# A change to a kernel

A Trainium2 kernel in raw Bass. Each change is traced through the code before it is run; then its result is given, and at the end why.

## The inputs

From the reference program:

~~~python
kernel_name = 'mk_vit_tower_postln_d1_tok_img256_r4_887709'
~~~

The reference program's inputs, by name, type and shape:

~~~text
x: float32 [4, 64, 128, 64]
L0_tok_W: float32 [64, 1152]
L0_attn_Wq: float32 [64, 64]
L0_attn_bq: float32 [64]
L0_attn_Wk: float32 [64, 64]
L0_attn_bk: float32 [64]
L0_attn_Wv: float32 [64, 64]
L0_attn_bv: float32 [64]
L0_ffn_Wq_pk: float32 [64, 512]
L0_ffn_pk_keys: float32 [2, 64, 8, 32]
L0_ffn_Wq: float32 [64, 512]
L0_ffn_keys_table: float32 [32768, 64]
L0_ffn_values_table: float32 [32768, 64]
L0_ffn_Wo: float32 [512, 64]
~~~

## The kernel

This version passes the check below. Parts that the changes do not touch are left out, as marked.

~~~python
from contextlib import ExitStack
import concourse.bass as bass
from concourse import mybir
F32, F16, BF16, U32 = mybir.dt.float32, mybir.dt.float16, mybir.dt.bfloat16, mybir.dt.uint32
ALU = mybir.AluOpType
ACT = mybir.ActivationFunctionType
AX_X = mybir.AxisListType.X
B, C, T, V = 4, 64, 128, 64
PATCH, STRIDE = 16, 8
N = T // STRIDE
S = V * N
P = 128
TPB = S // P
TILES = B * TPB
VT = P // N
D = 64
FREQS = PATCH // 2 + 1
H, NK, TOPK, DK = 8, 64, 16, 32
NKV = NK * NK
KV = 2 * D
SCALE = D ** -0.5
EPS = 1e-5
NEWTON = 3
NORM_STEPS = 4 + 3 * NEWTON
FRONT_STEPS = 3 + NORM_STEPS
ROUTE_STEPS = 17
NEG = -1e30
LOW = -3e38
SLOTS = 3
DENSE = 2
GH = H - DENSE
CHUNKS = NKV // P
PAIRS = CHUNKS // 2
PAIRS_AT = {3: (0, 4), 4: (4, 10), 5: (10, PAIRS)}
DENSE_STEPS = 11
GROUP = 4
LANES = 4
BLOCKS = [(0, 1, 16), (1, 1, 8), (2, 2, 5), (4, 4, 3), (8, 8, 1)]
CAND = sum(nr * nc_ for _, nr, nc_ in BLOCKS)
PLACES = -(-CAND // 8) * 8
MID = NKV // 2
def build(nc, x, w_tok, w_qkv, w_pk, keys, w_q, table, w_o, dft, ident_d, mask_d, iota_d, rank_d, select_d, hbase_d, out):
    with ExitStack() as ctx:
        def sb(name, shape, dt=F32):
            return ctx.enter_context(nc.sbuf_tensor(name, shape, dt))
        def ps(name, shape):
            return ctx.enter_context(nc.psum_tensor(name, shape, F32))
        def sem(name):
            return ctx.enter_context(nc.semaphore(name))
        ident = sb("ident", [P, P])
        identb = sb("identb", [P, P], BF16)
        mask = sb("mask", [P, S - P + S], BF16)
# ... lines 53 to 63 left out
        v1 = sb("v1", [P, TPB, D])
        kT = sb("kT", [D, H, S])
        vs = sb("vs", [P, TPB, H, D])
        xin = sb("xin", [P, T * VT])
        hT = sb("hT", [D + 1, P])
# ... lines 69 to 97 left out
        G = sb("G", [P, SLOTS, TOPK, KV])
        dense = sb("dense", [P, DENSE, CHUNKS, KV])
        wtok = dense[0:4 * FREQS].rearrange("p g c d -> p (g c) d")
        inv_sum = sb("inv_sum", [P, DENSE])
        zerob = sb("zerob", [P, DENSE * KV], BF16)
        dense_sum = sb("dense_sum", [P, DENSE * KV])
        stack = sb("stack", [P, DENSE, 2 * NK])
        picks = sb("picks", [P, DENSE, 2 * NK])
# ... lines 106 to 113 left out
        kvn = [sb(f"kvn_{i}", [P, KV]) for i in range(2)]
        qT = sb("qT", [D, H, P])
# ... lines 116 to 119 left out
        on = sb("on", [P, H * D])
        oT = sb("oT", [P, 4, P])
        col2 = [sb(f"col2_{i}", [P, 4]) for i in range(2)]
# ... lines 123 to 125 left out
        psS = ps("psS", [P, S])
        psT = ps("psT", [P, S])
        psA = ps("psA", [P, S])
        psO = ps("psO", [P, 512])
        psF = ps("psF", [D, P])
# ... lines 131 to 157 left out
        kv_summed = sem("kv_summed")
        v_ready = sem("v_ready")
        kT_done = sem("kT_done")
        kT_ready = sem("kT_ready")
        qT_done = sem("qT_done")
        qT_ready = sem("qT_ready")
        s2_done = sem("s2_done")
        max2_ready = sem("max2_ready")
        p2_ready = sem("p2_ready")
        p2T_done = sem("p2T_done")
        p2T_ready = sem("p2T_ready")
        pv2_done = sem("pv2_done")
        o_ready = sem("o_ready")
# ... lines 171 to 180 left out
        mix_step = sem("mix_step")
        scores_step = sem("scores_step")
# ... lines 183 to 192 left out
        pair_summed = sem("pair_summed")
        sums_taken = sem("sums_taken")
# ... lines 195 to 204 left out
        block = ctx.enter_context(nc.Block())
        def tile_in_batch(t):
            return t % TPB
        def own(engine):
            engine.sem_inc(own_waits, 1)
        @block.sync
        def _(sp):
            def load_x(t):
                src = x[bass.ds(t, 1)].rearrange("o c s v -> (o c) s v")
                view = xin[:].rearrange("p (s v) -> p s v", v=VT)
                sp.dma_start(view[0:C], src).then_inc(x_loaded, 16)
                sp.dma_start(view[C:P, 0:T - STRIDE], src[:, STRIDE:T]).then_inc(x_loaded, 16)
                sp.dma_start(view[C:P, T - STRIDE:T],
                             src[:, T - 1:T].broadcast_to([C, STRIDE, VT])).then_inc(x_loaded, 16)
# ... lines 219 to 231 left out
            def store(t):
                sp.wait_ge(y_ready, t + 1)
                own(sp)
                sp.dma_start(out[bass.ds(t, 1)].rearrange("o p d -> (o p) d"), yo[:]).then_inc(stored, 16)
                sp.wait_ge(stored, 16 * t + 16)
                sp.sem_inc(yo_free, 1)
# ... lines 238 to 245 left out
        def _(pool):
            nc.gpsimd.memset(vs[:], 0.0)
            nc.gpsimd.memset(kT[:], 0.0).then_inc(zeroed, 1)
            def gathers(t, first):
                for h in range(GH):
                    if h % GROUP == 0:
                        pool.wait_ge(routed, 2 * t + h // GROUP + 1)
                    if not (first and h < SLOTS):
                        pool.wait_ge(rows_used, GH * t + h - SLOTS + 1)
                    own(pool)
                    for k in range(TOPK):
                        pool.indirect_dma_start(
                            G[:, h % SLOTS, k, :], None, table,
                            bass.IndirectOffsetOnAxis(idx[:, h, k:k + 1], 0),
                        ).then_inc(gathered[h % SLOTS], 16)
# ... lines 261 to 264 left out
        def _(pe):
            def scores_T(probs, done):
                for j in range(TPB):
                    last = pe.transpose(psT[:, j * P:(j + 1) * P], probs[:, j * P:(j + 1) * P], ident[:])
                last.then_inc(done, 1)
            def masked_scores(t, dst, q, k, done):
                for i in range(2):
                    cols = dst[:, i * 512:(i + 1) * 512]
                    at = (TPB - 1) * P + i * 512 - tile_in_batch(t) * P
                    pe.matmul(cols, q, k[:, i * 512:(i + 1) * 512], start=True, stop=False)
                    last = pe.matmul(cols, identb[:], mask[:, bass.ds(at, 512)], start=False, stop=True)
                last.then_inc(done, 1)
            pe.wait_ge(c_loaded, 16 * (2 + len(consts)))
            for o in range(D):
                pe.matmul(psS[:, o * STRIDE:(o + 1) * STRIDE], wtok[:, o, :], dftm[:], start=True, stop=True)
# ... lines 280 to 282 left out
            pe.wait_ge(prep_act, 1)
            def front_tokens(t):
                pe.wait_ge(x_loaded, 48 * t + 48)
                xv = xin[:].rearrange("p (n s v) -> p s v n", s=STRIDE, v=VT)
                for s in range(STRIDE):
                    last = pe.matmul(psA[0:D, 0:P], weff[:, s, :], xv[:, s], start=(s == 0), stop=(s == STRIDE - 1))
                last.then_inc(tok_done, 1)
                pe.wait_ge(hT_ready, t + 1)
                pe.matmul(psA[0:D, 128:256], wqkv[:, 0, :], hT[:], start=True, stop=True)
                pe.matmul(psA[0:D, 256:384], wqkv[:, 1, :], hT[:], start=True, stop=True)
                pe.matmul(psA[:, 384:448], hT[:], wqkv[:, 2, :], start=True, stop=True)
                pe.transpose(psA[:, 448:512], hT[0:D, :], ident[0:D, 0:D]).then_inc(proj_done, 1)
            def front_attention(t):
                pe.wait_ge(qkv_ready, t + 1)
                masked_scores(t, psA, q1T[:], k1T[:], s1_done)
                pe.wait_ge(p1_ready, t + 1)
                scores_T(prob1, p1T_done)
                pe.wait_ge(p1T_ready, t + 1)
                for j in range(TPB):
                    last = pe.matmul(psA[:, 0:D], pT1[:, j * P:(j + 1) * P], v1[:, j, :],
                                     start=(j == 0), stop=(j == TPB - 1))
                last.then_inc(pv1_done, 1)
            def front_scores(t):
                pe.wait_ge(x1_ready, t + 1)
                own(pe)
                pe.transpose(psA[0:D, 128:256], x1[:], ident[:]).then_inc(x1T_done, 1)
                pe.wait_ge(x1T_ready, t + 1)
                for j in range(2):
                    last = pe.matmul(psA[:, j * 512:(j + 1) * 512], x1T[:], msim[:, j * 512:(j + 1) * 512],
                                     start=True, stop=True)
                last.then_inc(sims_done, 1)
                pe.wait_ge(sims_ready, t + 1)
            def queries(t):
                for h in range(H):
                    last = pe.matmul(psT[0:D, h * P:(h + 1) * P], wffq[:, h * D:(h + 1) * D], x1T[:],
                                     start=True, stop=True)
                last.then_inc(qT_done, 1)
                pe.wait_ge(qT_ready, t + 1)
            def dense_turn(t):
                pe.wait_ge(picks_ready, t + 1)
                for g in range(DENSE):
                    pe.transpose(psT[:, g * P:(g + 1) * P], stack[:, g, :], ident[:])
                    last = pe.transpose(psT[:, (DENSE + g) * P:(DENSE + g + 1) * P], picks[:, g, :], ident[:])
                last.then_inc(picksT_done, 1)
                pe.wait_ge(picksT_ready, t + 1)
            def dense_pairs(t, h, first_tile):
                first, end = PAIRS_AT[h]
                half = DENSE * P
                def score(q):
                    n = PAIRS * t + q
                    if not (first_tile and q == 0):
                        pe.wait_ge(exp_ready, n)
                        pe.wait_ge(wT_ready, n)
                    for c in range(2):
                        rows = select[:, 2 * q + c, :]
                        for i in range(3):
                            pe.matmul(psA[:, c * half:(c + 1) * half], rows, parts[i][:], start=(i == 0), stop=(i == 2))
                        last = pe.matmul(psA[:, (2 + c) * half:(3 + c) * half], rows, picksT[:], start=True, stop=True)
                    last.then_inc(pair_scored, 1)
                if first == 0:
                    pe.wait_ge(parts_ready, t + 1)
                    if first_tile:
                        pe.wait_ge(dense_loaded, 16 * DENSE)
                pe.wait_ge(o_ready, H * t + h - 1)
                score(first)
                pe.matmul(psO[:, 256:512], identb[:], zerob[:], start=True, stop=False)
                for q in range(first, end):
                    if q + 1 < end:
                        score(q + 1)
                    pe.wait_ge(wT_ready, PAIRS * t + q + 1)
                    for c in range(2):
                        for g in range(DENSE):
                            at = (DENSE * c + g) * P
                            last = pe.matmul(psO[:, 256 + g * KV:256 + (g + 1) * KV], wT[:, q % 2, at:at + P],
                                             dense[:, g, 2 * q + c, :],
                                             start=False, stop=False)
                    if q == end - 1:
                        last = pe.matmul(psO[:, 256:512], identb[:], zerob[:], start=False, stop=True)
                    last.then_inc(pair_summed, 1)
            def slot(new, old, first_tile=False):
                if old:
                    t, h = old
                    pe.wait_ge(p2_ready, H * t + h + 1)
                    scores_T(prob, p2T_done)
                    pe.wait_ge(p2T_ready, H * t + h + 1)
                    if not (first_tile and h == 0):
                        pe.wait_ge(o_ready, H * t + h)
                    if h in PAIRS_AT:
                        pe.wait_ge(sums_taken, len(PAIRS_AT) * t + list(PAIRS_AT).index(h) + 1)
                    for j in range(TPB):
                        last = pe.matmul(psO[:, h % 2 * D:(h % 2 + 1) * D], pT[:, j * P:(j + 1) * P], vs[:, j, h, :],
                                         start=(j == 0), stop=(j == TPB - 1))
                    last.then_inc(pv2_done, 1)
                if new:
                    t, h = new
                    pe.wait_ge(kv_summed, H * t + h + 1)
                    own(pe)
                    pe.transpose(psF[:], kvn[h % 2][:, 0:D], ident[:]).then_inc(kT_done, 1)
                    pe.wait_ge(kT_ready, H * t + h + 1)
                    pe.wait_ge(v_ready, H * t + h + 1)
                    masked_scores(t, psS, qT[:, h, :], kT[:, h, :], s2_done)
            def back(t):
                pe.wait_ge(o_ready, H * t + H)
                for c in range(4):
                    last = pe.transpose(psT[:, c * P:(c + 1) * P], on[:, c * P:(c + 1) * P], ident[:])
                last.then_inc(oT_done, 1)
                pe.wait_ge(oT_ready, t + 1)
                for c in range(4):
                    last = pe.matmul(psO[:, 2 * D:3 * D], oT[:, c, :], wo[:, c, :], start=(c == 0), stop=(c == 3))
                last.then_inc(wo_done, 1)
            def tile(t, first_tile=False, last_tile=False):
                for h in range(H):
                    slot((t, h), (t, h - 1) if h else None if first_tile else (t - 1, H - 1), first_tile)
                    if h == 1 and not first_tile:
                        back(t - 1)
                    if h == 3:
                        dense_turn(t)
                    if not last_tile:
                        if h == 1:
                            front_tokens(t + 1)
                        if h == 2:
                            front_attention(t + 1)
                        if h == 3:
                            front_scores(t + 1)
                        if h == 7:
                            queries(t + 1)
                    if h in PAIRS_AT:
                        dense_pairs(t, h, first_tile)
            front_tokens(0)
            front_attention(0)
            front_scores(0)
            queries(0)
            tile(0, first_tile=True)
            with pe.Fori(1, TILES - 1) as t:
                tile(t)
            tile(TILES - 1, last_tile=True)
            slot(None, (TILES - 1, H - 1))
            back(TILES - 1)
        @block.scalar
        def _(act):
            act.wait_ge(prep_pe, 1)
            nc.scalar.copy(weff[:].rearrange("p s o -> p o s"), psS[:, 0:512].rearrange("p (o s) -> p o s", s=STRIDE))
            nc.scalar.copy(msim[:], psT[0:D, :])
            act.wait_ge(zeroed, 4)
            nc.scalar.copy(mask[:, 0:S], prob1[:])
            nc.scalar.copy(mask[:, S:], pT1[:, 0:S - P])
            nc.scalar.copy(select[:].rearrange("p c m -> p (c m)"), onehots[:].rearrange("p g c k -> p (g c k)"))
            nc.scalar.copy(identb[:], ident[:]).then_inc(prep_act, 1)
            def front_tokens(t):
                j = tile_in_batch(t)
                act.wait_ge(tok_done, t + 1)
                nc.scalar.copy(hT[0:D, :], psA[0:D, 0:P]).then_inc(hT_ready, 1)
                act.wait_ge(proj_done, t + 1)
                nc.scalar.mul(q1T[:], psA[0:D, 128:256], SCALE)
                nc.scalar.copy(k1T[:, bass.ds(j * P, P)], psA[0:D, 256:384])
                nc.scalar.copy(v1[:, bass.ds(j, 1), :].rearrange("p o d -> p (o d)"), psA[:, 384:448])
                nc.scalar.copy(hn[:], psA[:, 448:512]).then_inc(qkv_ready, 1)
            def front_attention(t):
                act.wait_ge(max1_ready, t + 1)
                nc.scalar.activation(prob1[:], psA[:], ACT.Exp, bias=col[:, 1:2], accum_out=col[:, 2:3]).then_inc(p1_ready, 1)
                act.wait_ge(p1T_done, t + 1)
                nc.scalar.copy(pT1[:], psT[:]).then_inc(p1T_ready, 1)
            def front_scores(t):
                act.wait_ge(x1T_done, t + 1)
                nc.scalar.copy(x1T[:], psA[0:D, 128:256]).then_inc(x1T_ready, 1)
                act.wait_ge(sims_done, t + 1)
                nc.scalar.copy(sims[:].rearrange("p a h k -> p (a h k)"), psA[:]).then_inc(sims_ready, 1)
            def route_keys(t, r):
                act.wait_ge(cc_ready, 2 * t + r + 1)
                nc.scalar.copy(ccm[:, :, 0:CAND, :], cc[:, :, :, None].broadcast_to([P, GROUP, CAND, TOPK])).then_inc(ccm_ready, 1)
            def route_pairs(t, r):
                act.wait_ge(fd_ready, 2 * t + r + 1)
                nc.scalar.activation(fe[:], fd[:], ACT.Exp).then_inc(fe_ready, 1)
            def queries(t):
                act.wait_ge(qT_done, t + 1)
                nc.scalar.mul(qT[:].rearrange("p h q -> p (h q)"), psT[0:D, :], SCALE).then_inc(qT_ready, 1)
            def slot(new, old):
                if old:
                    t, h = old
                    c = col2[h % 2]
                    act.wait_ge(max2_ready, H * t + h + 1)
                    nc.scalar.activation(prob[:], psS[:], ACT.Exp, bias=c[:, 1:2], accum_out=c[:, 2:3]).then_inc(p2_ready, 1)
                    act.wait_ge(p2T_done, H * t + h + 1)
                    nc.scalar.copy(pT[:], psT[:]).then_inc(p2T_ready, 1)
                if new:
                    t, h = new
                    act.wait_ge(kv_summed, H * t + h + 1)
                    nc.scalar.copy(vs[:, bass.ds(tile_in_batch(t), 1), h, :].rearrange("p o d -> p (o d)"),
                                   kvn[h % 2][:, D:KV]).then_inc(v_ready, 1)
                    act.wait_ge(kT_done, H * t + h + 1)
                    nc.scalar.copy(kT[:, h, bass.ds(tile_in_batch(t) * P, P)], psF[:]).then_inc(kT_ready, 1)
            def dense_turn(t):
                act.wait_ge(picksT_done, t + 1)
                nc.scalar.copy(stackT[:], psT[:, 0:DENSE * P])
                nc.scalar.copy(parts[0][:], psT[:, 0:DENSE * P])
                nc.scalar.copy(picksT[:], psT[:, DENSE * P:2 * DENSE * P]).then_inc(picksT_ready, 1)
            def dense_pairs(t, h):
                for q in range(*PAIRS_AT[h]):
                    act.wait_ge(pair_scored, PAIRS * t + q + 1)
                    nc.scalar.activation(expT[:, q % 2, :], psA[:, 0:2 * DENSE * P], ACT.Exp).then_inc(exp_ready, 1)
            def back(t):
                act.wait_ge(oT_done, t + 1)
                nc.scalar.copy(oT[:].rearrange("p c q -> p (c q)"), psT[:, 0:512]).then_inc(oT_ready, 1)
            def tile(t, first_tile=False, last_tile=False):
                for h in range(H):
                    slot((t, h), (t, h - 1) if h else None if first_tile else (t - 1, H - 1))
                    if h == 0:
                        route_pairs(t, 1)
                    if h == 1 and not first_tile:
                        back(t - 1)
                    if h == 3:
                        dense_turn(t)
                    if not last_tile:
                        if h == 1:
                            front_tokens(t + 1)
                        if h == 2:
                            front_attention(t + 1)
                        if h == 3:
                            front_scores(t + 1)
                    if h in PAIRS_AT:
                        dense_pairs(t, h)
                    if not last_tile:
                        if h == 4 or h == 7:
                            route_keys(t + 1, 0 if h == 4 else 1)
                        if h == 5:
                            route_pairs(t + 1, 0)
                        if h == 7:
                            queries(t + 1)
            front_tokens(0)
            front_attention(0)
            front_scores(0)
            queries(0)
            route_keys(0, 0)
            route_pairs(0, 0)
            route_keys(0, 1)
            tile(0, first_tile=True)
            with act.Fori(1, TILES - 1) as t:
                tile(t)
            tile(TILES - 1, last_tile=True)
            slot(None, (TILES - 1, H - 1))
            back(TILES - 1)
        @block.vector
        def _(dve):
            def steps(s, per_call, call, first=0, last=None):
                k = [first]
                def link(ins):
                    k[0] += 1
                    assert k[0] <= per_call
                    ins.then_inc(s, 1)
                    dve.wait_ge(s, per_call * call + k[0])
                    return ins
                def closed():
                    assert k[0] == (per_call if last is None else last), k
                return link, closed
            nc.vector.memset(wtok, 0.0).then_inc(wtok_zeroed, 1)
            nc.vector.memset(k1T[:], 0.0).then_inc(zeroed, 1)
# ... lines 539 to 542 left out
            def norm(link, y, c, dst):
                link(nc.vector.bn_stats(c[:, 4:10], y[:]))
                own(dve)
                link(nc.vector.bn_aggr(c[:, 10:12], c[:, 4:10]))
                v, y0, t = c[:, 13:14], c[:, 12:13], c[:, 14:15]
                link(nc.vector.tensor_scalar(v, c[:, 11:12], EPS, None, ALU.add))
                link(nc.vector.tensor_scalar(y0.bitcast(U32), v.bitcast(U32), -0.5, float(0x5F3759DF), ALU.mult, ALU.add))
                for _ in range(NEWTON):
                    link(nc.vector.scalar_tensor_tensor(out=t, in0=v, scalar=y0, in1=y0, op0=ALU.mult, op1=ALU.mult))
                    link(nc.vector.tensor_scalar(t, t, -0.5, 1.5, ALU.mult, ALU.add))
                    link(nc.vector.tensor_scalar(y0, y0, t, None, ALU.mult))
                return nc.vector.tensor_scalar(dst[:], y[:], c[:, 10:11], c[:, 12:13], ALU.subtract, ALU.mult)
            def row_max(link, scores, c):
                link(nc.vector.tensor_reduce(c[:, 0:1], scores[:], AX_X, ALU.max))
                return nc.vector.tensor_scalar(c[:, 1:2], c[:, 0:1], -1.0, None, ALU.mult)
            def front_attention(t):
                link, closed = steps(front_step, FRONT_STEPS, t, 0, 1)
                dve.wait_ge(s1_done, t + 1)
                row_max(link, psA, col).then_inc(max1_ready, 1)
                closed()
            def front_scores(t):
                link, closed = steps(front_step, FRONT_STEPS, t, 1)
                dve.wait_ge(p1_ready, t + 1)
                link(nc.vector.reciprocal(col[:, 3:4], col[:, 2:3]))
                dve.wait_ge(pv1_done, t + 1)
                link(nc.vector.scalar_tensor_tensor(out=y1[:], in0=psA[:, 0:D], scalar=col[:, 3:4], in1=hn[:],
                                                    op0=ALU.mult, op1=ALU.add))
                norm(link, y1, col, x1).then_inc(x1_ready, 1)
                closed()
            rows = [(a, g) for a in range(2) for g in range(GROUP)]
            def route_keys(t, r):
                link, closed = steps(route_step, ROUTE_STEPS, 2 * t + r, 0, 6)
                if r == 0:
                    dve.wait_ge(sims_ready, t + 1)
                    own(dve)
                for a, g in rows:
                    last = nc.vector.max(rs[:, a, g, 0:8], sims[:, a, GROUP * r + g, :])
                link(last)
                own(dve)
                for a, g in rows:
                    nc.vector.max_index(ri[:, a, g, 0:8], rs[:, a, g, 0:8], sims[:, a, GROUP * r + g, :])
                for a, g in rows:
                    last = nc.vector.match_replace(rest[:, a, g, :], rs[:, a, g, 0:8], sims[:, a, GROUP * r + g, :], LOW)
                link(last)
                own(dve)
                for a, g in rows:
                    last = nc.vector.max(rs[:, a, g, 8:16], rest[:, a, g, :])
                link(last)
                own(dve)
                for a, g in rows:
                    last = nc.vector.max_index(ri[:, a, g, 8:16], rs[:, a, g, 8:16], rest[:, a, g, :])
                link(last)
                link(nc.vector.tensor_scalar(code1[:], ri[:, 1], float(NK), float(-MID), ALU.mult, ALU.add))
                def pairs(dst, row, column):
                    at = 0
                    for r0, nr, n_c in BLOCKS:
                        shape = [P, GROUP, nr, n_c]
                        ins = nc.vector.tensor_tensor(
                            dst[:, :, at:at + nr * n_c].rearrange("p g (r c) -> p g r c", c=n_c),
                            row[:, :, r0:r0 + nr, None].broadcast_to(shape),
                            column[:, :, None, 0:n_c].broadcast_to(shape), ALU.add)
                        at += nr * n_c
                    return ins
                pairs(cc, ri[:, 0], code1[:]).then_inc(cc_ready, 1)
                link(pairs(cs, rs[:, 0], rs[:, 1]))
                closed()
            def route_pairs(t, r):
                link, closed = steps(route_step, ROUTE_STEPS, 2 * t + r, 6, 11)
                own(dve)
                for g in range(GROUP):
                    last = nc.vector.max(fs[:, g, 0:8], cs[:, g, :])
                link(last)
                own(dve)
                for g in range(GROUP):
                    nc.vector.max_index(pos[:, g, 0:8], fs[:, g, 0:8], cs[:, g, :])
                for g in range(GROUP):
                    last = nc.vector.match_replace(cs2[:, g, :], fs[:, g, 0:8], cs[:, g, :], LOW)
                link(last)
                own(dve)
                for g in range(GROUP):
                    last = nc.vector.max(fs[:, g, 8:16], cs2[:, g, :])
                link(last)
                nc.vector.tensor_tensor(fd[:], fs[:], fs[:, :, 0:1].broadcast_to([P, GROUP, TOPK]),
                                        ALU.subtract).then_inc(fd_ready, 1)
                for g in range(GROUP):
                    last = nc.vector.max_index(pos[:, g, 8:16], fs[:, g, 8:16], cs2[:, g, :])
                link(last)
                link(nc.vector.tensor_copy(posh[:], pos[:]))
                closed()
            def route_rows(t, r):
                link, closed = steps(route_step, ROUTE_STEPS, 2 * t + r, 11)
                n_g = GROUP - DENSE * r
                heads = slice(GROUP * r, GROUP * r + n_g)
                shape = [P, GROUP, PLACES, TOPK]
                link(nc.vector.tensor_tensor(eq, posh[:, :, None, :].broadcast_to(shape),
                                             iota[:, None, 0:PLACES, :].broadcast_to(shape), ALU.is_equal))
                dve.wait_ge(ccm_ready, 2 * t + r + 1)
                link(nc.vector.tensor_tensor(eq, eq, ccm[:], ALU.mult))
                dve.wait_ge(fe_ready, 2 * t + r + 1)
                nc.vector.tensor_reduce(fsum[:, 0, :], fe[:], AX_X, ALU.add)
                n = PLACES
                for _ in range(3):
                    n //= 2
                    link(nc.vector.tensor_tensor(eq[:, :, 0:n, :], eq[:, :, 0:n, :], eq[:, :, n:2 * n, :], ALU.add))
                nc.vector.reciprocal(fsum[:, 1, :], fsum[:, 0, :])
                link(nc.vector.tensor_reduce(picked[:], eq[:, :, 0:n, :].rearrange("p g c k -> p g k c"), AX_X, ALU.add))
                if r == 1:
                    nc.vector.tensor_copy(inv_sum[:], fsum[:, 1, n_g:GROUP])
                nc.vector.tensor_tensor(wgt[:, heads, :], fe[:, 0:n_g], fsum[:, 1, 0:n_g, None].broadcast_to([P, n_g, TOPK]),
                                        ALU.mult)
                nc.vector.tensor_tensor(idx[:, heads, :], picked[:, 0:n_g], hbase[:, heads, :], ALU.add).then_inc(routed, 1)
                closed()
            def dense_picks(t):
                link, closed = steps(dense_step, DENSE_STEPS, t, 0, 9)
                g0 = GROUP - DENSE
                link(nc.vector.tensor_scalar(digit[:], picked[:, g0:], 1.0 / NK, MID / NK - (NK - 1) / (2 * NK),
                                             ALU.mult, ALU.add))
                link(nc.vector.tensor_scalar(digit[:], digit[:], 12582912.0, None, ALU.add))
                nc.vector.tensor_copy(pick_keys[:, 1], ri[:, 0, g0:])
                link(nc.vector.tensor_scalar(pick_keys[:, 0], digit[:], -12582912.0, None, ALU.add))
                for b in range(2):
                    shape = [P, DENSE, NK]
                    nc.vector.tensor_tensor(stack[:, :, b * NK:(b + 1) * NK], sims[:, 1 - b, GH:H, :],
                                            rs[:, 1 - b, g0:, 0:1].broadcast_to(shape), ALU.subtract)
                shape = [P, 2 * DENSE, NK, TOPK]
                keys_of = pick_keys[:].rearrange("p b g k -> p (b g) k")
                link(nc.vector.tensor_tensor(onehots[:], keys_of[:, :, None, :].broadcast_to(shape),
                                             iota[:, None, :, :].broadcast_to(shape), ALU.is_equal))
                ranks = onehots[:, DENSE:2 * DENSE]
                link(nc.vector.tensor_tensor(ranks, ranks, rank_code[:, None, None, :].broadcast_to([P, DENSE, NK, TOPK]),
                                             ALU.mult))
                n = TOPK
                for _ in range(3):
                    n //= 2
                    link(nc.vector.tensor_tensor(onehots[:, :, :, 0:n], onehots[:, :, :, 0:n], onehots[:, :, :, n:2 * n],
                                                 ALU.add))
                for b in range(2):
                    of = onehots[:, b * DENSE:(b + 1) * DENSE]
                    last = nc.vector.tensor_tensor(picks[:, :, b * NK:(b + 1) * NK], of[:, :, :, 0], of[:, :, :, 1], ALU.add)
                link(last)
                dve.sem_inc(picks_ready, 1)
                closed()
            def dense_parts(t):
                link, closed = steps(dense_step, DENSE_STEPS, t, 9)
                dve.wait_ge(picksT_ready, t + 1)
                link(nc.vector.tensor_tensor(stackT[:], stackT[:], parts[0][:], ALU.subtract))
                link(nc.vector.tensor_copy(parts[1][:], stackT[:]))
                nc.vector.tensor_tensor(parts[2][:], stackT[:], parts[1][:], ALU.subtract).then_inc(parts_ready, 1)
                closed()
            def dense_pairs(t, h, first_tile):
                for q in range(*PAIRS_AT[h]):
                    n = PAIRS * t + q
                    dve.wait_ge(exp_ready, n + 1)
                    if not (first_tile and q < 2):
                        dve.wait_ge(pair_summed, n - 1)
                    nc.vector.scalar_tensor_tensor(out=wT[:, q % 2, :], in0=psA[:, 2 * DENSE * P:4 * DENSE * P],
                                                   scalar=TOPK + 0.5, in1=expT[:, q % 2, :],
                                                   op0=ALU.is_gt, op1=ALU.mult).then_inc(wT_ready, 1)
                first, end = PAIRS_AT[h]
                dve.wait_ge(pair_summed, PAIRS * t + end)
                sums = psO[:, 256:512]
                if first == 0:
                    nc.vector.tensor_copy(dense_sum[:], sums).then_inc(sums_taken, 1)
                else:
                    nc.vector.tensor_tensor(dense_sum[:], dense_sum[:], sums, ALU.add).then_inc(sums_taken, 1)
            def slot(new, old, older, meanwhile=None, first_tile=False):
                if old:
                    t, h = old
                    link, closed = steps(scores_step, 1, H * t + h)
                    dve.wait_ge(s2_done, H * t + h + 1)
                    row_max(link, psS, col2[h % 2]).then_inc(max2_ready, 1)
                    closed()
                if older:
                    t, h = older
                    c = col2[h % 2]
                    link, closed = steps(mix_step, 1, H * t + h)
                    dve.wait_ge(p2_ready, H * t + h + 1)
                    link(nc.vector.reciprocal(c[:, 3:4], c[:, 2:3]))
                    dve.wait_ge(pv2_done, H * t + h + 1)
                    nc.vector.tensor_scalar(on[:, h * D:(h + 1) * D], psO[:, h % 2 * D:(h % 2 + 1) * D], c[:, 3:4], None,
                                            ALU.mult).then_inc(o_ready, 1)
                    closed()
                if new and new[1] >= GH:
                    t, h = new
                    g = h - GH
                    dve.wait_ge(v_ready, H * t + h - 1)
                    dve.wait_ge(kT_done, H * t + h - 1)
                    nc.vector.tensor_scalar(kvn[h % 2][:], dense_sum[:, g * KV:(g + 1) * KV], inv_sum[:, g:g + 1],
                                            None, ALU.mult).then_inc(kv_summed, 1)
                elif new:
                    t, h = new
                    dve.wait_ge(routed, 2 * t + h // GROUP + 1)
                    dve.wait_ge(gathered[h % SLOTS], 16 * TOPK * (GH // SLOTS * t + h // SLOTS + 1))
                    link, closed = steps(sum_step, TOPK // LANES + 1, GH * t + h)
                    for k in range(TOPK):
                        row, w, to = G[:, h % SLOTS, k, :], wgt[:, h, k:k + 1], part[:, k % LANES, :]
                        if k < LANES:
                            last = nc.vector.tensor_scalar(to, row, w, None, ALU.mult)
                        else:
                            last = nc.vector.scalar_tensor_tensor(out=to, in0=row, scalar=w, in1=to,
                                                                  op0=ALU.mult, op1=ALU.add)
                        if k % LANES == LANES - 1:
                            link(last)
                    dve.sem_inc(rows_used, 1)
                    link(nc.vector.tensor_tensor(part[:, 0:2, :], part[:, 0:2, :], part[:, 2:4, :], ALU.add))
                    if not (first_tile and h < 2):
                        dve.wait_ge(v_ready, H * t + h - 1)
                        dve.wait_ge(kT_done, H * t + h - 1)
                    nc.vector.tensor_tensor(kvn[h % 2][:], part[:, 0, :], part[:, 1, :], ALU.add).then_inc(kv_summed, 1)
                    closed()
                if meanwhile:
                    meanwhile()
            def back(t):
                link, closed = steps(back_step, 1 + NORM_STEPS, t)
                dve.wait_ge(wo_done, t + 1)
                link(nc.vector.tensor_tensor(y2[:], psO[:, 2 * D:3 * D], x1c[:], ALU.add))
                dve.wait_ge(yo_free, t + 1)
                norm(link, y2, colb, yo).then_inc(y_ready, 1)
                closed()
            def tile(t, first_tile=False, last_tile=False):
                for h in range(H):
                    meanwhile = {0: lambda: route_pairs(t, 1), 1: lambda: route_rows(t, 1)}
                    if not last_tile:
                        meanwhile[5] = lambda: route_pairs(t + 1, 0)
                        meanwhile[6] = lambda: route_rows(t + 1, 0)
                        meanwhile[7] = lambda: route_keys(t + 1, 1)
                    slot((t, h), (t, h - 1) if h else None if first_tile else (t - 1, H - 1),
                         (t, h - 2) if h > 1 else None if first_tile else (t - 1, H - 2 + h), meanwhile.get(h), first_tile)
                    if h == 1 and not first_tile:
                        back(t - 1)
                    if h == 1:
                        dve.wait_ge(x1_ready, t + 1)
                        nc.vector.tensor_copy(x1c[:], x1[:])
                    if not last_tile:
                        if h == 2:
                            front_attention(t + 1)
                        if h == 3:
                            front_scores(t + 1)
                    if h == 2:
                        dense_picks(t)
                    if h == 3:
                        dense_parts(t)
                    if h in PAIRS_AT:
                        dense_pairs(t, h, first_tile)
                    if h == 4 and not last_tile:
                        route_keys(t + 1, 0)
            dve.wait_ge(c_loaded, 16 * (2 + len(consts)))
            front_attention(0)
            front_scores(0)
            route_keys(0, 0)
            route_pairs(0, 0)
            route_rows(0, 0)
            route_keys(0, 1)
            tile(0, first_tile=True)
            with dve.Fori(1, TILES - 1) as t:
                tile(t)
            tile(TILES - 1, last_tile=True)
            slot(None, (TILES - 1, H - 1), (TILES - 1, H - 2))
            slot(None, None, (TILES - 1, H - 1))
            back(TILES - 1)
def shape_constants():
    import numpy as np
    f = np.arange(FREQS)[:, None]
    rows = []
    for half in range(2):
        angle = 2 * np.pi * f * (np.arange(STRIDE)[None, :] + STRIDE * half) / PATCH
        rows += [np.cos(angle) / np.sqrt(PATCH), -np.sin(angle) / np.sqrt(PATCH)]
    dft = np.concatenate(rows, 0).astype(np.float32)
    ident = np.eye(P, dtype=np.float32)
    strip = np.where(np.arange(2 * S - P)[None, :] <= S - P + np.arange(P)[:, None], 0.0, NEG).astype(np.float32)
    iota = np.broadcast_to(np.arange(NK)[None, :, None], (P, NK, TOPK)).reshape(P, -1).astype(np.float16)
# ... lines 814 to 817 left out
    select = np.concatenate([row // NK == digit, row % NK == digit], 0).astype(np.float16)
    return dft, ident, strip, iota, ranks, select, hbase
def kernel(x, L0_tok_W, L0_attn_Wq, L0_attn_bq, L0_attn_Wk, L0_attn_bk, L0_attn_Wv, L0_attn_bv,
           L0_ffn_Wq_pk, L0_ffn_pk_keys, L0_ffn_Wq, L0_ffn_keys_table, L0_ffn_values_table, L0_ffn_Wo):
    import numpy as np
    import concourse.bacc as bacc
    from concourse.bass_utils import run_bass_kernel_spmd
    dft, ident, strip, iota, ranks, select, hbase = shape_constants()
    a = np.ascontiguousarray
    qkv = np.stack([np.concatenate([np.asarray(w), np.asarray(b)[None, :]], 0) for w, b in
                    ((L0_attn_Wq, L0_attn_bq), (L0_attn_Wk, L0_attn_bk), (L0_attn_Wv, L0_attn_bv))], 1)
    arrays = {
# ... lines 830 to 836 left out
        "w_o": a(L0_ffn_Wo),
        "dft": dft, "ident_d": ident, "mask_d": strip, "iota_d": iota, "rank_d": ranks,
        "select_d": select, "hbase_d": hbase,
    }
    nc = bacc.Bacc("TRN2", target_bir_lowering=False, num_devices=1)
    aps = {n: nc.dram_tensor(n, v.shape, mybir.dt.from_np(v.dtype), kind="ExternalInput").ap()
           for n, v in arrays.items()}
    out = nc.dram_tensor("out", (TILES, P, D), F32, kind="ExternalOutput").ap()
# ... lines 845 to 848 left out
~~~

## The check

Each version is built for the chip and then run in the instruction-level simulator with its race detector on. The run must end, and the outputs must be finite and agree with the reference within bounds. A version can fail by a data race, a semaphore race, a deadlock, NaN or inf, wrong values, a read of memory that it has not written, or a refusal by the build. The simulator fills memory that was never written with NaN and refuses most reads of bytes that still belong to an earlier tile.

## Change 1, to the kernel above

~~~diff
--- before.py
+++ after.py
@@ -31,7 +31,7 @@
 GH = H - DENSE
 CHUNKS = NKV // P
 PAIRS = CHUNKS // 2
-PAIRS_AT = {3: (0, 4), 4: (4, 10), 5: (10, PAIRS)}
+PAIRS_AT = {2: (0, 4), 3: (4, 8), 4: (8, 12), 5: (12, PAIRS)}
 DENSE_STEPS = 11
 GROUP = 4
 LANES = 4
@@ -360,10 +360,21 @@
                         last = pe.matmul(psO[:, 256:512], identb[:], zerob[:], start=False, stop=True)
                     last.then_inc(pair_summed, 1)
             def slot(new, old, first_tile=False):
+                if new:
+                    t, h = new
+                    pe.wait_ge(kv_summed, H * t + h + 1)
+                    own(pe)
+                    pe.transpose(psF[:], kvn[h % 2][:, 0:D], ident[:]).then_inc(kT_done, 1)
                 if old:
                     t, h = old
                     pe.wait_ge(p2_ready, H * t + h + 1)
                     scores_T(prob, p2T_done)
+                if new:
+                    t, h = new
+                    pe.wait_ge(kT_ready, H * t + h + 1)
+                    masked_scores(t, psS, qT[:, h, :], kT[:, h, :], s2_done)
+                if old:
+                    t, h = old
                     pe.wait_ge(p2T_ready, H * t + h + 1)
                     if not (first_tile and h == 0):
                         pe.wait_ge(o_ready, H * t + h)
@@ -373,14 +384,6 @@
                         last = pe.matmul(psO[:, h % 2 * D:(h % 2 + 1) * D], pT[:, j * P:(j + 1) * P], vs[:, j, h, :],
                                          start=(j == 0), stop=(j == TPB - 1))
                     last.then_inc(pv2_done, 1)
-                if new:
-                    t, h = new
-                    pe.wait_ge(kv_summed, H * t + h + 1)
-                    own(pe)
-                    pe.transpose(psF[:], kvn[h % 2][:, 0:D], ident[:]).then_inc(kT_done, 1)
-                    pe.wait_ge(kT_ready, H * t + h + 1)
-                    pe.wait_ge(v_ready, H * t + h + 1)
-                    masked_scores(t, psS, qT[:, h, :], kT[:, h, :], s2_done)
             def back(t):
                 pe.wait_ge(o_ready, H * t + H)
                 for c in range(4):
@@ -393,21 +396,20 @@
             def tile(t, first_tile=False, last_tile=False):
                 for h in range(H):
                     slot((t, h), (t, h - 1) if h else None if first_tile else (t - 1, H - 1), first_tile)
-                    if h == 1 and not first_tile:
-                        back(t - 1)
-                    if h == 3:
+                    if h == 0 and not last_tile:
+                        front_tokens(t + 1)
+                    if h == 1:
+                        if not first_tile:
+                            back(t - 1)
+                        if not last_tile:
+                            front_attention(t + 1)
                         dense_turn(t)
-                    if not last_tile:
-                        if h == 1:
-                            front_tokens(t + 1)
-                        if h == 2:
-                            front_attention(t + 1)
-                        if h == 3:
-                            front_scores(t + 1)
-                        if h == 7:
-                            queries(t + 1)
+                    if h == 2 and not last_tile:
+                        front_scores(t + 1)
                     if h in PAIRS_AT:
                         dense_pairs(t, h, first_tile)
+                    if h == 7 and not last_tile:
+                        queries(t + 1)
             front_tokens(0)
             front_attention(0)
             front_scores(0)
@@ -457,6 +459,13 @@
                 act.wait_ge(qT_done, t + 1)
                 nc.scalar.mul(qT[:].rearrange("p h q -> p (h q)"), psT[0:D, :], SCALE).then_inc(qT_ready, 1)
             def slot(new, old):
+                if new:
+                    t, h = new
+                    act.wait_ge(kv_summed, H * t + h + 1)
+                    nc.scalar.copy(vs[:, bass.ds(tile_in_batch(t), 1), h, :].rearrange("p o d -> p (o d)"),
+                                   kvn[h % 2][:, D:KV]).then_inc(v_ready, 1)
+                    act.wait_ge(kT_done, H * t + h + 1)
+                    nc.scalar.copy(kT[:, h, bass.ds(tile_in_batch(t) * P, P)], psF[:]).then_inc(kT_ready, 1)
                 if old:
                     t, h = old
                     c = col2[h % 2]
@@ -464,13 +473,6 @@
                     nc.scalar.activation(prob[:], psS[:], ACT.Exp, bias=c[:, 1:2], accum_out=c[:, 2:3]).then_inc(p2_ready, 1)
                     act.wait_ge(p2T_done, H * t + h + 1)
                     nc.scalar.copy(pT[:], psT[:]).then_inc(p2T_ready, 1)
-                if new:
-                    t, h = new
-                    act.wait_ge(kv_summed, H * t + h + 1)
-                    nc.scalar.copy(vs[:, bass.ds(tile_in_batch(t), 1), h, :].rearrange("p o d -> p (o d)"),
-                                   kvn[h % 2][:, D:KV]).then_inc(v_ready, 1)
-                    act.wait_ge(kT_done, H * t + h + 1)
-                    nc.scalar.copy(kT[:, h, bass.ds(tile_in_batch(t) * P, P)], psF[:]).then_inc(kT_ready, 1)
             def dense_turn(t):
                 act.wait_ge(picksT_done, t + 1)
                 nc.scalar.copy(stackT[:], psT[:, 0:DENSE * P])
@@ -486,26 +488,23 @@
             def tile(t, first_tile=False, last_tile=False):
                 for h in range(H):
                     slot((t, h), (t, h - 1) if h else None if first_tile else (t - 1, H - 1))
-                    if h == 0:
-                        route_pairs(t, 1)
-                    if h == 1 and not first_tile:
-                        back(t - 1)
-                    if h == 3:
+                    if h == 0 and not last_tile:
+                        front_tokens(t + 1)
+                    if h == 1:
+                        if not first_tile:
+                            back(t - 1)
+                        if not last_tile:
+                            front_attention(t + 1)
                         dense_turn(t)
-                    if not last_tile:
-                        if h == 1:
-                            front_tokens(t + 1)
-                        if h == 2:
-                            front_attention(t + 1)
-                        if h == 3:
-                            front_scores(t + 1)
+                    if h == 2 and not last_tile:
+                        front_scores(t + 1)
                     if h in PAIRS_AT:
                         dense_pairs(t, h)
                     if not last_tile:
+                        if h == 3 or h == 6:
+                            route_keys(t + 1, h // 3 - 1)
                         if h == 4 or h == 7:
-                            route_keys(t + 1, 0 if h == 4 else 1)
-                        if h == 5:
-                            route_pairs(t + 1, 0)
+                            route_pairs(t + 1, h // 3 - 1)
                         if h == 7:
                             queries(t + 1)
             front_tokens(0)
@@ -515,6 +514,7 @@
             route_keys(0, 0)
             route_pairs(0, 0)
             route_keys(0, 1)
+            route_pairs(0, 1)
             tile(0, first_tile=True)
             with act.Fori(1, TILES - 1) as t:
                 tile(t)
@@ -705,23 +705,7 @@
                     nc.vector.tensor_copy(dense_sum[:], sums).then_inc(sums_taken, 1)
                 else:
                     nc.vector.tensor_tensor(dense_sum[:], dense_sum[:], sums, ALU.add).then_inc(sums_taken, 1)
-            def slot(new, old, older, meanwhile=None, first_tile=False):
-                if old:
-                    t, h = old
-                    link, closed = steps(scores_step, 1, H * t + h)
-                    dve.wait_ge(s2_done, H * t + h + 1)
-                    row_max(link, psS, col2[h % 2]).then_inc(max2_ready, 1)
-                    closed()
-                if older:
-                    t, h = older
-                    c = col2[h % 2]
-                    link, closed = steps(mix_step, 1, H * t + h)
-                    dve.wait_ge(p2_ready, H * t + h + 1)
-                    link(nc.vector.reciprocal(c[:, 3:4], c[:, 2:3]))
-                    dve.wait_ge(pv2_done, H * t + h + 1)
-                    nc.vector.tensor_scalar(on[:, h * D:(h + 1) * D], psO[:, h % 2 * D:(h % 2 + 1) * D], c[:, 3:4], None,
-                                            ALU.mult).then_inc(o_ready, 1)
-                    closed()
+            def slot(new, old, older, first_tile=False):
                 if new and new[1] >= GH:
                     t, h = new
                     g = h - GH
@@ -750,8 +734,22 @@
                         dve.wait_ge(kT_done, H * t + h - 1)
                     nc.vector.tensor_tensor(kvn[h % 2][:], part[:, 0, :], part[:, 1, :], ALU.add).then_inc(kv_summed, 1)
                     closed()
-                if meanwhile:
-                    meanwhile()
+                if old:
+                    t, h = old
+                    link, closed = steps(scores_step, 1, H * t + h)
+                    dve.wait_ge(s2_done, H * t + h + 1)
+                    row_max(link, psS, col2[h % 2]).then_inc(max2_ready, 1)
+                    closed()
+                if older:
+                    t, h = older
+                    c = col2[h % 2]
+                    link, closed = steps(mix_step, 1, H * t + h)
+                    dve.wait_ge(p2_ready, H * t + h + 1)
+                    link(nc.vector.reciprocal(c[:, 3:4], c[:, 2:3]))
+                    dve.wait_ge(pv2_done, H * t + h + 1)
+                    nc.vector.tensor_scalar(on[:, h * D:(h + 1) * D], psO[:, h % 2 * D:(h % 2 + 1) * D], c[:, 3:4], None,
+                                            ALU.mult).then_inc(o_ready, 1)
+                    closed()
             def back(t):
                 link, closed = steps(back_step, 1 + NORM_STEPS, t)
                 dve.wait_ge(wo_done, t + 1)
@@ -761,31 +759,28 @@
                 closed()
             def tile(t, first_tile=False, last_tile=False):
                 for h in range(H):
-                    meanwhile = {0: lambda: route_pairs(t, 1), 1: lambda: route_rows(t, 1)}
-                    if not last_tile:
-                        meanwhile[5] = lambda: route_pairs(t + 1, 0)
-                        meanwhile[6] = lambda: route_rows(t + 1, 0)
-                        meanwhile[7] = lambda: route_keys(t + 1, 1)
                     slot((t, h), (t, h - 1) if h else None if first_tile else (t - 1, H - 1),
-                         (t, h - 2) if h > 1 else None if first_tile else (t - 1, H - 2 + h), meanwhile.get(h), first_tile)
-                    if h == 1 and not first_tile:
-                        back(t - 1)
+                         (t, h - 2) if h > 1 else None if first_tile else (t - 1, H - 2 + h), first_tile)
+                    if h == 0:
+                        dense_picks(t)
                     if h == 1:
+                        if not first_tile:
+                            back(t - 1)
                         dve.wait_ge(x1_ready, t + 1)
                         nc.vector.tensor_copy(x1c[:], x1[:])
-                    if not last_tile:
-                        if h == 2:
+                        if not last_tile:
                             front_attention(t + 1)
-                        if h == 3:
-                            front_scores(t + 1)
-                    if h == 2:
-                        dense_picks(t)
-                    if h == 3:
                         dense_parts(t)
+                    if h == 2 and not last_tile:
+                        front_scores(t + 1)
                     if h in PAIRS_AT:
                         dense_pairs(t, h, first_tile)
-                    if h == 4 and not last_tile:
-                        route_keys(t + 1, 0)
+                    if not last_tile:
+                        if h == 3 or h == 6:
+                            route_keys(t + 1, h // 3 - 1)
+                        if h == 4 or h == 7:
+                            route_pairs(t + 1, h // 3 - 1)
+                            route_rows(t + 1, h // 3 - 1)
             dve.wait_ge(c_loaded, 16 * (2 + len(consts)))
             front_attention(0)
             front_scores(0)
@@ -793,6 +788,8 @@
             route_pairs(0, 0)
             route_rows(0, 0)
             route_keys(0, 1)
+            route_pairs(0, 1)
+            route_rows(0, 1)
             tile(0, first_tile=True)
             with dve.Fori(1, TILES - 1) as t:
                 tile(t)
~~~

### Trace

1. The hunks in order.
- `PAIRS_AT` becomes {2:(0,4), 3:(4,8), 4:(8,12), 5:(12,16)}. It drives psA, psO[256:512], wT, expT, pair_scored, pair_summed and sums_taken.
- PE `slot`: kvn transpose first (psF), then scores_T(prob), then masked_scores (psS), then the PV matmul (psO). The v_ready wait is gone.
- PE `tile`: front_tokens at h=0; back, front_attention and dense_turn at h=1; front_scores at h=2.
- ACT `slot`: the vs and kT copies move ahead of Exp and pT.
- ACT `tile` and prologue: the same moves, route_keys at h=3 and 6, route_pairs at h=4 and 7, and route_pairs(0,1) up front.
- DVE `slot`: kvn is produced first, then row_max of h-1, then the mix of h-2. `meanwhile` is gone.
- DVE `tile` and prologue: dense_picks at h=0, dense_parts at h=1, routing at h=3, 4, 6 and 7, and route_pairs/route_rows(0,1) up front.

2. `PAIRS_AT`. CHUNKS = 4096/128 = 32 and PAIRS = 16, so the ranges cover 0 to 15 exactly. PV for an old h in 2..5 waits `sums_taken >= 4*t + index + 1`, and DVE increments it once per entry, so four per tile. At h=2, dense_pairs waits `o_ready >= 8t+1`, the mix of head 0, which DVE does in slot 2 before its own dense_pairs. The psO group opens after that and closes at q == end-1, with no other psO matmul inside. The next PV waits for sums_taken. No bank overlap appears here.

3. PE `slot`, psS and psT. Does masked_scores for h overwrite psS while Exp of h-1 reads it? PE passed `p2_ready, H*t+h+1` for the old head before it, and row_max preceded Exp through max2_ready. It closes. scores_T fills psT; the pT copy is acknowledged by p2T_ready before back, queries or dense_turn use psT.

4. The removed `pe.wait_ge(v_ready, ...)`. Who orders the vs write of head h before PV reads it in slot h+1? ACT does the vs copy in slot h and the pT copy in slot h+1, and PE waits p2T_ready of head h. The Trainium skill describes ScalarE's queue as strict FIFO, and the ACT front_tokens block likewise signals a run of copies through its last one. The vs copy is far ahead in that queue, and DVE's max2_ready chain also runs through kT_ready of the same head, which ACT issues after the vs copy. This one closes.

5. Cross-engine cycle, trip h=1 of tile t. DVE: kv(1), row_max(0) needing s2_done from PE slot 0, mix(t-1,7) needing pv2_done from PE slot 0, then back. PE slot 1: PV(0) waits `o_ready >= 8t`, which that mix supplies; back waits the same count. ACT: vs/kT of head 1, Exp of head 0, back, front_attention, dense_turn. The three orders agree. At h=4 and h=7, ACT's route_pairs waits fd_ready from DVE, and DVE's route_rows waits ccm_ready (ACT at h=3 or 6) and fe_ready. They agree too.
The SP loop order between load_x and store is left out, so whether x(t+1) arrives before back(t-1) is not judged.

6. psA. front_tokens(t+1) at h=0 follows the last pair of tile t-1, for which PE waited wT_ready, and DVE waited exp_ready before that. pv1 stays in psA[:,0:64] through slot 2, which touches only psF, psT, psS and psO. front_scores then waits x1_ready. dense_pairs(2) comes after sims_ready. No conflict.

7. Routing state. The order of calls on route_step is keys, pairs, rows for (t+1,0), then for (t+1,1), so the counts 17*call+6, +11, +17 rise in order. dense_picks(t) at h=0 reads picked, ri and rs of (t,1), untouched until route_keys(t+1,0) at h=3; sims is replaced only after x1_ready(t+1) at h=2. wgt and idx for heads 0..3 are rewritten at h=4, after slot 3 waited its gathers. Heads 4 and 5 are rewritten at h=7, after slot 5. inv_sum is rewritten at h=7, after slot 7 read it. These close.

8. DVE `slot`, neighbours of the moved kvn write. For h in {6,7}: `nc.vector.tensor_scalar(kvn[h % 2][:], dense_sum[:, g * KV:(g + 1) * KV], inv_sum[:, g:g + 1], ...)`. Who wrote dense_sum, and what is waited for? At h=5, dense_pairs ends with `nc.vector.tensor_tensor(dense_sum[:], dense_sum[:], sums, ALU.add).then_inc(sums_taken, 1)`. Nothing in `tile` follows at h=5: routing is at 3, 4, 6 and 7. The next DVE instruction is slot 6's kvn.
Before it stand only `dve.wait_ge(v_ready, H * t + h - 1)` and `dve.wait_ge(kT_done, H * t + h - 1)`. At t=0, h=6 both ask for 5, meaning heads 0..4. ACT and PE met those in slot 4, before the add was issued. Neither depends on that add.

9. Was this covered before? In the earlier order slot 6 began with row_max of head 5, whose `link(nc.vector.tensor_reduce(...))` increments scores_step and waits for it, and then with the mix link on mix_step. A wait for a later DVE instruction covered the add. The move puts both links after the read.
Could engine order be enough? The Trainium skill's VectorE page says the drain between DVE ops does not make a same-engine read-after-write safe without a semaphore, and measured a stale tail of the previous op's output. `link` throughout marks the same need in this code. Nothing on DVE waits on sums_taken.
So the read of dense_sum[:, 0:128] in slot 6 is unordered with the write just before it. It occurs on every schedule, in tile 0 already.

10. Other DVE reads after writes. dense_sum from h=2 to 3, 3 to 4 and 4 to 5 has the sum_step, scores_step and mix_step links between. Slot 7 reads dense_sum after slot 6's links. inv_sum is written at h=7 of the tile before, many links earlier. wgt has the `routed` wait. picked is linked before dense_picks. x1c has later links before back reads it. The slot 6 read stands alone.

11. Weighing. The reordered PE and ACT slots and the routing buffers hold. The fault is the dense_sum read at h=6, certain in program text and met in the first tile. The simulator's in-order values may come out right, but the race detector should report two accesses that nothing orders. The forecast is a data race on dense_sum between the h=5 add and the h=6 kvn scaling.

Verdict before the run: it fails with a data race (chance of passing: 8 in 100).

### Result

The version failed with a data race.

~~~text
RaceCondition: Single-core race (core 0)
READ(dense_sum) without proper synchronization with prior op WRITE(dense_sum) which is DVE instruction #455, but this READ is only synchronized with DVE instructions through #454.
Prior Instruction I-3873 : DVE TensorTensor wait:S[pair_summed]>=16 out=[dt.float32@dense_sum_set:[[256, 128], [1, 256]]] in=[dt.float32@dense_sum_set:[[256, 128], [1, 256]], dt.float32@psO_set+256:[[512, 128], [1, 256]]] op=AluOpType.add  update:S[sums_taken]++1
Current Instruction I-3876 : DVE TensorScalarPtr wait:S[kT_done]>=5 out=[dt.float32@kvn_0_set:[[128, 128], [1, 128]]] in=[dt.float32@dense_sum_set:[[256, 128], [1, 128]], dt.float32@inv_sum_set:[[2, 128], [1, 1]]] op0=AluOpType.mult reverse0=False op1=AluOpType.bypass reverse1=False apply_transpose=False is_tensor_scalar_addr=False is_scalar_tensor_tensor=False is_tensor_tensor_scan=False negate_second_output=False  update:S[kv_summed]++1
~~~

## Trying a fix

Steps 8 and 9 found it: the WRITE is the h=5 add, DVE #455, waiting `pair_summed` at 16; the READ is slot 6's kvn scaling, covered through #454, its `kT_done>=5` being tile 0's `H * t + h - 1`. A wait on the add's own `sums_taken` is needed.

~~~diff
--- before.py
+++ after.py
@@ -710,4 +710,5 @@
                     t, h = new
                     g = h - GH
+                    dve.wait_ge(sums_taken, len(PAIRS_AT) * (t + 1))
                     dve.wait_ge(v_ready, H * t + h - 1)
                     dve.wait_ge(kT_done, H * t + h - 1)
~~~

`sums_taken` rises four times a tile and reaches 4*(t+1) with the h=5 add, so the new wait orders the scaling after it. DVE issued that add earlier and the count never falls, so no cycle arises; slot 7 meets the same satisfied count. The remaining risk is a second fault behind the first, likely in the left-out SP order of load_x and store. Chance of passing: 83 in 100.

The patched version passed the check.

The pass confirms that the added wait orders the `dense_sum` read after the add and that no second fault stops this check, so the feared `load_x` and `store` order, a guess at left-out lines, did not fail; the patched version was not run on a chip. The patch cures the fault and keeps every part of the change. It holds back only Vector work behind the needed order. A wait on `sums_taken` at the end of `dense_pairs` would also do. The try's "is needed" is too strict: a wait, before the read, that a later Vector compute instruction satisfies would order it too, as the links did in the passing kernel.

## Why change 1 failed

Engine order does not make a read-after-write on the Vector engine safe, as the VectorE page and the message show; for the check it needs a wait or an explicit drain. In the passing kernel, slot 6 began with `row_max` and then the mix, each with a `link` that waited for a later Vector increment, and these stood between add and read.

On a chip the page measured stale reads for such consecutive ops (the tail columns, and per-partition scalars). The read here is of columns 0 to 127 of 256, so actual damage is not run; the ordering is missing there as well.

The trace in hindsight. The forecast of a data race was right, by the right cause; steps 8 and 9 decided it. The message settles that engine order does not count for the checker between these two Vector instructions, with no wait that covers the first.

Step 6 holds: from tile 1 on, before front_tokens(t+1) at h=0 of tile t, the last use of psA on PE is the last pair of tile t-1, at h=5; in tile 0 it is front_scores(0), after which PE waits `sims_ready`. Step 10 holds too: the patched version passed with no new wait before the `dense_sum` adds, so the links between them suffice. Step 5 left the SP order open, and the patched version ran to its end with it.

To carry over. When a change reorders blocks on the Vector engine, list for each moved read the last Vector write of the same buffer and find, before the read, a wait that this write, or a later Vector compute instruction, satisfies, or an explicit drain between the two. Waits inside the blocks that used to stand between may have been the only ordering.
